# A change to a kernel

A Trainium2 kernel in raw Bass. Each change is traced through the code before it is run; then its result is given, and at the end why.

## The inputs

From the reference program:

~~~python
kernel_name = 'mk_perceiver_d2_seqx_r8_e46d29'
~~~

The reference program's inputs, by name, type and shape:

~~~text
x: float32 [64, 32, 128]
ctx_1024: float32 [64, 257, 128]
mask_Bx1x1xS2_fk0: float32 [64, 1, 1, 257]
mask_BxS2_bk0: bool [64, 257]
L0_xattn_Wq: float32 [128, 128]
L0_xattn_bq: float32 [128]
L0_xattn_Wk: float32 [128, 128]
L0_xattn_bk: float32 [128]
L0_xattn_Wv: float32 [128, 128]
L0_xattn_bv: float32 [128]
L0_xattn_Wo: float32 [128, 128]
L0_xattn_bo: float32 [128]
L0_attn_Wq: float32 [128, 128]
L0_attn_Wk: float32 [128, 64]
L0_attn_Wv: float32 [128, 64]
L0_attn_memory: float32 [64, 64]
L0_attn_memory_norm: float32 [64]
L0_attn_memory_weight: float32 [1]
L0_ffn_router_w: float32 [128, 8]
L0_ffn_router_b: float32 [8]
L0_ffn_w1: float32 [8, 128, 512]
L0_ffn_b1: float32 [8, 512]
L0_ffn_w2: float32 [8, 512, 128]
L0_ffn_b2: float32 [8, 128]
L1_xattn_Wq: float32 [128, 1024]
L1_xattn_Wkv: float32 [128, 2048]
L1_xattn_Wout: float32 [1024, 128]
L1_xattn_bout: float32 [128]
L1_xattn_g_media: float32 [128]
L1_xattn_b_media: float32 [128]
L1_xattn_g_latent: float32 [128]
L1_xattn_b_latent: float32 [128]
L1_attn_dw_w: float32 [128, 1, 4]
L1_attn_dw_b: float32 [128]
L1_attn_pw_w: float32 [128, 128]
L1_attn_pw_b: float32 [128]
L1_attn_ln1_g: float32 [128]
L1_attn_ln1_b: float32 [128]
L1_attn_f_w: float32 [384, 128]
L1_attn_f_b: float32 [384]
L1_attn_dp_w: float32 [128, 192]
L1_attn_ln2_g: float32 [128]
L1_attn_ln2_b: float32 [128]
L1_attn_mlp_w1: float32 [512, 128]
L1_attn_mlp_b1: float32 [512]
L1_attn_mlp_w2: float32 [128, 512]
L1_attn_mlp_b2: float32 [128]
L1_attn_ln3_g: float32 [128]
L1_attn_ln3_b: float32 [128]
L1_ffn_w_gate: float32 [512, 128]
L1_ffn_w_up: float32 [512, 128]
L1_ffn_w_down: float32 [128, 512]
~~~

## The kernel

This version passes the check below. Parts that the changes do not touch are left out, as marked.

~~~python
import concourse.bass as bass
from concourse import mybir
from contextlib import ExitStack
F32 = mybir.dt.float32
I32 = mybir.dt.int32
BF16 = mybir.dt.bfloat16
ALU = mybir.AluOpType
ACT = mybir.ActivationFunctionType
AXX = mybir.AxisListType.X
BATCH, LAT, D, CTX = 64, 32, 128, 257
TOK = BATCH * LAT
HEADS = 16
# ... lines 13 to 17 left out
class Core:
    def __init__(self, nc, ctx):
        self.nc, self.ctx = nc, ctx
        self.bank = ctx.enter_context(nc.psum_tensor("bank", [128, 8, CHUNK], F32))
        self.xT = self.sb("xT", [128, TOK])
        self.yT = self.sb("yT", [128, TOK])
        self.ident = self.sb("ident", [128, 128])
        self.mean_w = self.sb("mean_w", [128, 128])
        self.out = self.sb("rows_out", [128, TILES, 128])
        self.norm_sems = [self.sem(f"norm_{n}") for n in ("mean", "centred", "squared", "var", "log", "rstd", "scaled")]
        self.norms = 0
        self.rows_moved = self.sem("rows_moved")
        self.eps, self.eps_twice = self.sb("eps", [128, 1]), self.sb("eps_twice", [128, 1])
        self.spent, self.spent_sems = ExitStack(), []
    def sb(self, name, shape, dt=F32, ctx=None):
        return (ctx or self.ctx).enter_context(self.nc.sbuf_tensor(name, shape, dt))
    def sem(self, name):
        return self.ctx.enter_context(self.nc.semaphore(name))
    def stage_sem(self, name):
# ... lines 37 to 42 stand in the diff
    body(0, True, False)
    with eng.Fori(1, turns - 1) as i:
        body(i, False, False)
    body(turns - 1, False, True)
def unrolled(turns, body):
    for i in range(turns):
        body(i, i == 0, i == turns - 1)
class Weights:
    def __init__(self, core):
        def sb(prefix, shapes, dt=F32):
            return {n: core.sb(f"{prefix}_{n}", shape, dt) for n, shape in shapes.items()}
        square = [128, 128]
        self.a = sb("wa", {"wq": square, "wk": square, "wv": square, "wo": square, "bias": [128, 4], "bv": square})
        self.ctx_last, self.mask = core.sb("wa_ctx_last", [128, BATCH]), core.sb("wa_mask", [BATCH, CTX])
        self.low_dram = core.nc.dram_tensor("mask0_low", (BATCH, CTX), F32, kind="Internal").ap()
        self.vl_dram = core.nc.dram_tensor("values_last", (4, BATCH, 32), F32, kind="Internal").ap()
        self.edge_loaded, self.mask_loaded, self.mask_scaled, self.low_stored = (
            core.sem(f"wa_{n}") for n in ("edge_loaded", "mask_loaded", "mask_scaled", "low_stored"))
        self.b = sb("wb", {"wq": square, "wk": square, "wv": square, "mem": square, "norm_col": [128, 1], "gate": [128, 4]})
# ... lines 62 to 66 left out
    def load(self, sp, t):
# ... lines 68 to 71 left out
        sp.dma_start(self.a["bv"][:], t["L0_xattn_bv"].broadcast_to([128, 128])).then_inc(self.a_loaded, 16)
# ... lines 73 to 75 left out
    def load_b(self, sp, t):
# ... lines 77 to 83 left out
        sp.dma_start(self.b["gate"][:, 0:1], t["L0_attn_memory_weight"].broadcast_to([128, 1])).then_inc(self.b_loaded, 16)
    def load_rest(self, sp, t):
        sp.dma_start(self.c["router"][:], t["L0_ffn_router_w"]).then_inc(self.rest_loaded, 16)
        sp.dma_start(self.c["router_b"][:], t["L0_ffn_router_b"].broadcast_to([128, 8])).then_inc(self.rest_loaded, 16)
# ... lines 88 to 96 left out
def setup(core, t):
    nc = core.nc
    loaded, built = core.rows_moved, core.sem("const_built")
    with nc.Block() as block:
# ... lines 101 to 113 left out
        def _(pool):
            nc.gpsimd.memset(core.ident[:], 0.0).then_inc(built, 1)
            nc.gpsimd.memset(core.mean_w[:], 1.0 / D).then_inc(built, 1)
# ... lines 117 to 119 left out
            nc.gpsimd.affine_select(out=core.ident[:], in_=core.ident[:], compare_op=ALU.not_equal, fill=1.0,
                                    base=0, pattern=[[-1, 128]], channel_multiplier=1).then_inc(built, 1)
def layernorm(core, name, src, dst, gamma=None, beta=None, twice=False, room=None, fetch=None):
    nc = core.nc
    mean, var = core.bank[:, 0:4, :], core.bank[:, 4:8, :]
    with ExitStack() as own:
        sq, rstd = room or [core.sb(f"{name}_{n}", [128, TOK], ctx=own) for n in ("sq", "rstd")]
        mean_ready, centred, squared, var_ready, log_ready, rstd_ready, scaled = core.norm_sems
        before = core.norms * NCH
        core.norms += 1
        spent, spent_sems = core.spent, core.spent_sems
        core.spent, core.spent_sems = ExitStack(), []
        own.enter_context(spent)
        block = own.enter_context(nc.Block())
        @block.sync
        def _(sp):
            for handle in spent_sems:
                sp.sem_clear(handle)
            if fetch is not None:
                fetch(sp)
        @block.tensor
        def _(pe):
            for s in range(NCH + 1):
                if s < NCH:
                    nc.tensor.matmul(mean[:, s, :], core.mean_w[:], chunk(src, s), start=True, stop=True).then_inc(mean_ready, 1)
# ... lines 145 to 150 stand in the diff
                if s < NCH:
                    dve.wait_ge(mean_ready, before + s + 1)
                    nc.vector.tensor_tensor(chunk(dst, s), chunk(src, s), mean[:, s, :], ALU.subtract).then_inc(centred, 1)
                if s >= 2:
                    c = s - 2
                    dve.wait_ge(rstd_ready, before + c + 1)
                    nc.vector.tensor_tensor(chunk(dst, c), chunk(dst, c), chunk(rstd, c), ALU.mult).then_inc(scaled, 1)
                    if gamma is not None:
                        dve.wait_ge(scaled, before + c + 1)
                        nc.vector.tensor_scalar(chunk(dst, c), chunk(dst, c), gamma, beta, ALU.mult, ALU.add)
        @block.scalar
        def _(act):
            nc.scalar.preload_act_table_set("natural_log_exp_and_others")
            for s in range(NCH + 1):
                if s < NCH:
                    act.wait_ge(centred, before + s + 1)
                    nc.scalar.activation(chunk(sq, s), chunk(dst, s), ACT.Square).then_inc(squared, 1)
                if s >= 1:
# ... lines 169 to 172 left out
                    nc.scalar.activation(chunk(rstd, s - 1), chunk(rstd, s - 1), ACT.Exp, scale=-0.5).then_inc(rstd_ready, 1)
def cross_attention_0(core, t):
    nc = core.nc
    DH, GROUPS, RING = D // HEADS, 4, 4
    QUADS = BATCH // RING
    layernorm(core, "ln0", core.xT, core.yT)
    with ExitStack() as own:
# ... lines 180 to 187 left out
        kT, qb = sb("a_kT", [128, 2, CTX]), sb("a_qb", [128, 2, 4, LAT])
        v = sb("a_v", [128, 2, 2, 4, GROUPS, DH + 1])
        P, nmax = sb("a_p", [128, 2, GROUPS, CTX]), sb("a_nmax", [128, 2, GROUPS])
        pT = sb("a_pT", [128, 2, 2, GROUPS, 4, LAT])
# ... lines 192 to 194 left out
        S = [core.bank[:, g, 0:CTX] for g in range(GROUPS)]
        TP = [core.bank[:, 4 + k, :] for k in range(2)]
        KP, VP = core.bank[:, 6, 0:CTX], core.bank[:, 7, 0:256]
        OP = core.bank[:, 7, 256:256 + GROUPS * (DH + 1)].rearrange("p (g d) -> p g d", g=GROUPS)
# ... lines 199 to 202 left out
        s_made, masked, exp_made, edge_made = (sem(f"a_{n}") for n in ("s_made", "masked", "exp_made", "edge_made"))
        t_made, t_copied, o_made, o_kept = (sem(f"a_{n}") for n in ("t_made", "t_copied", "o_made", "o_kept"))
        inverted, scaled, turned, out_made = (sem(f"a_{n}") for n in ("inverted", "scaled", "turned", "out_made"))
        with nc.Block() as block:
            @block.gpsimd
            def _(pool):
                nc.gpsimd.memset(own_head[:], 1.0).then_inc(head_step, 1)
                nc.gpsimd.memset(v[:], 1.0).then_inc(ones_made, 1)
                step = 1
                for g in range(GROUPS):
                    rows = own_head[32 * g:32 * g + 32, :]
                    for base, by in ((0, 1), (DH - 1, -1)):
                        pool.wait_ge(head_step, step)
                        nc.gpsimd.affine_select(out=rows, in_=rows, compare_op=ALU.is_ge, fill=0.0, base=base,
                                                pattern=[[-DH * by, 4]], channel_multiplier=by).then_inc(head_step, 1)
                        step += 1
# ... lines 219 to 234 left out
        with nc.Block() as block:
            @block.sync
            def _(sp):
                def load(i, r, first=False):
# ... lines 239 to 242 left out
                    if not first:
                        sp.wait_ge(masked, (n - (RING - 1)) * GROUPS)
                    sp.dma_start(low[:, r, :], w.low_dram[bass.ds(n, 1), :].broadcast_to([128, CTX])).then_inc(low_loaded[r], 16)
# ... lines 246 to 253 left out
                for h in range(4):
                    sp.dma_start(vlast[32 * h:32 * h + 32].rearrange("p b g d -> p (b g d)"),
                                 w.vl_dram[h:h + 1].rearrange("h b e -> h (b e)").broadcast_to([32, BATCH * 32])).then_inc(vl_loaded, 16)
# ... lines 257 to 267 left out
            def _(pool):
                def queries(i, r, first=False):
# ... lines 270 to 272 left out
                    rows = qT[:, bass.ds(n * LAT, LAT)].unsqueeze(1).broadcast_to([128, 4, LAT])
                    heads = own_head[:].unsqueeze(2).broadcast_to([128, 4, LAT])
                    nc.gpsimd.tensor_tensor(qb[:, r % 2], rows, heads, ALU.mult).then_inc(qb_made, 1)
                def edges(i, r, first):
                    n = i * RING + r
                    pool.wait_ge(exp_made, (n + 1) * GROUPS)
# ... lines 279 to 281 left out
                    nc.gpsimd.tensor_tensor(edge[:, r % 2, :, 0:DH], vlast[:, bass.ds(n, 1)].rearrange("p a g d -> p (a g) d"),
                                            probs.broadcast_to([128, GROUPS, DH]), ALU.mult)
# ... lines 284 to 294 left out
            def _(pe):
# ... lines 296 to 301 left out
                def values(i, r, first=False):
                    n = i * RING + r
                    if not first:
                        pe.wait_ge(o_kept, n - 1)
                    for k in range(2):
                        ins = nc.tensor.matmul(VP[:, 128 * k:128 * k + 128], ctT[:, r % RING, 128 * k:128 * k + 128], wv[:], start=True, stop=True)
                    ins.then_inc(v_made, 1)
                def scores(i, r, first=False):
# ... lines 310 to 312 left out
                    if not first:
                        pe.wait_ge(masked, n * GROUPS)
# ... lines 315 to 317 left out
                def transposes(i, r, first=False):
                    n = i * RING + r
                    pe.wait_ge(exp_made, (n + 1) * GROUPS)
                    if not first:
                        pe.wait_ge(t_copied, n * 2)
                    for k in range(2):
                        for g in range(GROUPS):
                            ins = nc.tensor.transpose(TP[k][:, 128 * g:128 * g + 128], P[:, r % 2, g, 128 * k:128 * k + 128], core.ident[:])
# ... lines 326 to 338 left out
                def body(i, first, last):
                    for r in range(RING):
# ... lines 341 to 347 left out
                        if not (last and r == RING - 1):
                            values(i, r + 1, first and r == 0)
                keys(0, 0, True)
                values(0, 0, True)
# ... lines 352 to 356 left out
            def _(act):
                def exponential(i, r, g):
                    n = i * RING + r
                    act.wait_ge(masked, n * GROUPS + (g + 1))
                    nc.scalar.activation(P[:, r % 2, g, :], P[:, r % 2, g, :], ACT.Exp, bias=nmax[:, r % 2, g:g + 1], scale=-1.0).then_inc(exp_made, 1)
                def transposed(i, r, k, first):
                    n = i * RING + r
                    act.wait_ge(t_made, n * 2 + (k + 1))
                    if not (first and r < 2):
                        act.wait_ge(o_made, n - 1)
                    nc.scalar.activation(pT[:, r % 2, k].rearrange("p g h q -> p (g h q)"), TP[k], ACT.Copy).then_inc(t_copied, 1)
                def body(i, first, last):
                    for r in range(RING):
                        ahead = not (last and r == RING - 1)
                        if ahead:
                            for g in range(2):
                                exponential(i, r + 1, g)
                        for k in range(2):
                            transposed(i, r, k, first)
                        if ahead:
                            for g in range(2, GROUPS):
                                exponential(i, r + 1, g)
                for g in range(GROUPS):
                    exponential(0, 0, g)
                peeled(act, QUADS, body)
            @block.vector
            def _(dve):
                def mask(i, r, first=False):
# ... lines 385 to 389 left out
                    for g in range(GROUPS):
                        dve.wait_ge(s_made, n * GROUPS + (g + 1))
                        nc.vector.nop(nofuse=True)
                        nc.vector.tensor_tensor_reduce(P[:, r % 2, g, :], S[g], low[:, r % RING, :], -1.0, 3.4e38, ALU.add, ALU.min,
                                                       accum_out=nmax[:, r % 2, g:g + 1]).then_inc(masked, 1)
# ... lines 395 to 400 left out
                def values(i, r, first=False):
                    n = i * RING + r
                    dve.wait_ge(v_made, n + 1)
                    if not first:
                        dve.wait_ge(o_made, n - 1)
                    nc.vector.tensor_tensor(v[:, r % 2, :, :, :, 0:DH].rearrange("p k h g d -> p k (h g) d"), VP.rearrange("p (k h d) -> p k h d", k=2, d=DH),
                                            bv[:].rearrange("p (h d) -> p h d", d=DH).unsqueeze(1).broadcast_to([128, 2, HEADS, DH]), ALU.add).then_inc(v_copied, 1)
# ... lines 408 to 414 left out
                def divide(i, r):
# ... lines 416 to 419 left out
                    nc.vector.tensor_tensor(orow[:, bass.ds(n, 1)].rearrange("p a g d -> p (a g) d"), osum[:, :, 0:DH], orecip[:].unsqueeze(2).broadcast_to([128, GROUPS, DH]), ALU.mult).then_inc(scaled, 1)
                def body(i, first, last):
                    for r in range(RING):
# ... lines 423 to 430 left out
                        if not (last and r == RING - 1):
                            values(i, r + 1, first and r == 0)
# ... lines 433 to 435 left out
                values(0, 0, True)
# ... lines 437 to 454 left out
def memory_attention_0(core, t):
    nc = core.nc
    DH, KV = 8, 64
    GROUPS = BATCH // 4
    layernorm(core, "ln1", core.xT, core.yT)
    with ExitStack() as own:
# ... lines 461 to 471 left out
        with nc.Block() as block:
            @block.gpsimd
            def _(pool):
                step = 0
                def select(m, base, pattern, by):
                    nonlocal step
                    pool.wait_ge(mask_step, step)
                    nc.gpsimd.affine_select(out=m, in_=m, compare_op=ALU.is_ge, fill=0.0, base=base, pattern=pattern,
                                            channel_multiplier=by).then_inc(mask_step, 1)
                    step += 1
# ... lines 482 to 484 left out
                step = 3
                pool.wait_ge(mask_step, step)
                nc.gpsimd.affine_select(out=place[:], in_=place[:], compare_op=ALU.not_equal, fill=1.0, base=0,
                                        pattern=[[-2, TILES], [-1, 2], [0, KV]], channel_multiplier=1).then_inc(mask_step, 1)
                step += 1
# ... lines 490 to 521 left out
            def _(act):
                act.wait_ge(w_loaded, 128)
                act.wait_ge(gate_step, 2)
                nc.scalar.activation(gate[:, 1:2], gate[:, 0:1], ACT.Exp, scale=-1.0).then_inc(gate_step, 1)
        with ExitStack() as loop:
            sb = lambda n, s, dt=F32: core.sb(n, s, dt, loop)
            qb = sb("b_qb", [128, 2, 4, 4, LAT])
            kb = sb("b_kb", [128, 2, 4, 4, LAT])
            yg = sb("b_yg", [128, 2, 4, 4, LAT])
            vb = sb("b_vb", [128, 2, 4, 128])
            p = sb("b_p", [128, 2, 4, 4, LAT])
            pT = sb("b_pT", [128, 2, 4, 128])
            top, total, rtotal = (sb(f"b_{n}", [128, 2, 16]) for n in ("top", "total", "rtotal"))
            odiag = sb("b_odiag", [128, 2, 4, 4, LAT])
            S = [core.bank[:, n, :].rearrange("p (c k) -> p c k", k=LAT) for n in (0, 1)]
            TP, OP, VP = (core.bank[:, n, :].rearrange("p (b k) -> p b k", b=4) for n in (2, 3, 4))
            qb_made, yg_made, vb_cleared, v_made, v_copied, s_made = (sem(f"b_{n}") for n in ("qb_made", "yg_made", "vb_cleared", "v_made", "v_copied", "s_made"))
            top_made, shifted, exp_made, summed, recip, normed = (sem(f"b_{n}") for n in ("top_made", "shifted", "exp_made", "summed", "recip", "normed"))
# ... lines 540 to 552 left out
            def _(pool):
                def body(i, first, last):
                    for j in range(2):
# ... lines 556 to 560 left out
                        for g in range(4):
                            nc.gpsimd.tensor_tensor(kb[:, j, :, g, :], keys, key_scale[:, g:g + 1].unsqueeze(2).broadcast_to([128, 4, LAT]), ALU.mult)
                            ins = nc.gpsimd.tensor_tensor(qb[:, j, :, g, :], queries, own_head[:, g:g + 1].unsqueeze(2).broadcast_to([128, 4, LAT]), ALU.mult)
                        ins.then_inc(qb_made, 1)
                nc.gpsimd.memset(vb[:], 0.0).then_inc(vb_cleared, 1)
                unrolled(GROUPS // 2, body)
            @block.tensor
            def _(pe):
                def transposes(i, j, first=False):
# ... lines 570 to 573 left out
                    for b in range(4):
                        ins = nc.tensor.transpose(TP[:, b, :], p[:, j % 2, b].rearrange("p c k -> p (c k)"), core.ident[:])
# ... lines 576 to 585 left out
                def output(i, j, first=False):
# ... lines 587 to 591 left out
                    for b in range(4):
                        ins = nc.tensor.matmul(OP[:, b, :], vb[:, j % 2, b, :], pT[:, j % 2, b, :], start=True, stop=True)
                    ins.then_inc(o_made, 1)
                def values(i, j, first):
                    n = i * 2 + j
                    if not (first and j == 0):
                        pe.wait_ge(v_copied, n)
                    pe.wait_ge(yg_made, n + 1)
                    for b in range(4):
                        ins = nc.tensor.matmul(VP[:, b, :], yg[:, j, b].rearrange("p r q -> p (r q)"), wv[:], start=True, stop=True)
                    ins.then_inc(v_made, 1)
                    retrieve(n)
                def retrieve(n):
                    c = due(n, 2)
                    if c is not None:
                        pe.wait_ge(elu_made, c + 1)
                        if c:
                            pe.wait_ge(num_kept, c)
                            pe.wait_ge(turned_kept, c)
                        nc.tensor.matmul(NUM, mem[:], chunk(high, c), start=True, stop=True)
                        for m in range(4):
                            ins = nc.tensor.matmul(DEN[:, 2 * m:2 * m + 2], high[:, 512 * c + 128 * m:512 * c + 128 * m + 128], norm[:], start=True, stop=True)
                        ins.then_inc(num_made, 1)
                    c = due(n, 3)
                    if c is not None:
                        pe.wait_ge(inverted, c + 1)
                        nc.tensor.transpose(TURNED, inverse[:], core.ident[:]).then_inc(turned, 1)
                    c = due(n, 5)
                    if c is not None:
                        pe.wait_ge(turned_kept, c + 1)
                        if c:
                            pe.wait_ge(weighed, c)
                        for m in range(4):
                            ins = nc.tensor.matmul(SPREAD[:, 128 * m:128 * m + 128], place[0:8, m].rearrange("r s d -> r (s d)"), inverse_t[:], start=True, stop=True)
                        ins.then_inc(spread, 1)
                def body(i, first, last):
                    for j in range(2):
# ... lines 629 to 633 left out
                        values(i, j, first)
# ... lines 635 to 638 left out
                values(1, 0, False)
                transposes(1, -1)
                scores(1, 1, False)
                output(1, -1)
                values(1, 1, False)
                for i in range(2, GROUPS // 2):
                    body(i, False, False)
                for j in (-2, -1):
                    transposes(GROUPS // 2, j)
                    output(GROUPS // 2, j)
            @block.scalar
            def _(act):
                def transposed(i, j):
                    act.wait_ge(t_made, i * 2 + j + 1)
                    nc.scalar.activation(pT[:, j % 2], TP, ACT.Copy).then_inc(t_copied, 1)
                def masked(i, j, first=False):
                    act.wait_ge(o_made, i * 2 + j + 1)
                    if not first:
                        act.wait_ge(o_copied, i * 2 + j - 1)
                    for h in range(4):
                        ins = nc.scalar.activation(odiag[:, j % 2, :, h, :], OP[:, :, 32 * h:32 * h + 32], ACT.Copy, scale=own_head[:, h:h + 1])
# ... lines 660 to 677 stand in the diff
                        nc.scalar.activation(chunk(high, c), chunk(qT, c), ACT.Relu).then_inc(relu_made, 1)
                        act.wait_ge(clipped, c + 1)
                        nc.scalar.activation(chunk(low, c), chunk(low, c), ACT.Exp).then_inc(expd, 1)
                    c = due(n, 3)
                    if c is not None:
                        act.wait_ge(num_made, c + 1)
                        act.wait_ge(elu_made, c + 1)
                        nc.scalar.activation(chunk(low, c), NUM, ACT.Copy).then_inc(num_kept, 1)
                    c = due(n, 4)
                    if c is not None:
                        act.wait_ge(turned, c + 1)
# ... lines 689 to 718 stand in the diff
                    n = i * 2 + j
                    dve.wait_ge(s_made, n + 1)
                    nc.vector.tensor_reduce(top[:, j], S[j], AXX, ALU.max).then_inc(top_made, 1)
                    dve.wait_ge(top_made, n + 1)
                    nc.vector.tensor_tensor(p[:, j].rearrange("p b c k -> p (b c) k"), S[j], top[:, j].unsqueeze(2).broadcast_to([128, 16, LAT]),
                                            ALU.subtract).then_inc(shifted, 1)
                def normalise(i, j):
                    n, jj = i * 2 + j, j % 2
                    probs = p[:, jj].rearrange("p b c k -> p (b c) k")
                    dve.wait_ge(exp_made, n + 1)
                    nc.vector.tensor_reduce(total[:, jj], probs, AXX, ALU.add).then_inc(summed, 1)
                    dve.wait_ge(summed, n + 1)
                    nc.vector.reciprocal(rtotal[:, jj], total[:, jj]).then_inc(recip, 1)
                    dve.wait_ge(recip, n + 1)
                    nc.vector.tensor_tensor(probs, probs, rtotal[:, jj].unsqueeze(2).broadcast_to([128, 16, LAT]), ALU.mult).then_inc(normed, 1)
                def output(i, j):
                    n = i * 2 + j
                    dve.wait_ge(o_masked, n + 1)
                    nc.vector.tensor_reduce(aT[:, bass.ds(n * 128, 128)].rearrange("p (b q) -> p b q", b=4),
                                            odiag[:, j % 2].rearrange("p b h q -> p b q h"), AXX, ALU.add).then_inc(o_copied, 1)
                def retrieve(n):
                    c = due(n, 0)
                    if c is not None:
                        nc.vector.tensor_scalar(chunk(low, c), chunk(qT, c), 0.0, None, ALU.min).then_inc(clipped, 1)
                    c = due(n, 1)
                    if c is not None:
                        dve.wait_ge(relu_made, c + 1)
                        dve.wait_ge(expd, c + 1)
                        nc.vector.scalar_tensor_tensor(chunk(high, c), chunk(low, c), -1.0, chunk(high, c), ALU.add, ALU.add).then_inc(elu_made, 1)
                    c = due(n, 3)
                    if c is not None:
                        dve.wait_ge(num_made, c + 1)
                        if c:
                            dve.wait_ge(turned, c)
                        nc.vector.reciprocal(inverse[:], DEN).then_inc(inverted, 1)
                    c = due(n, 6)
                    if c is not None:
                        dve.wait_ge(num_kept, c + 1)
                        dve.wait_ge(spread, c + 1)
                        nc.vector.tensor_tensor(chunk(low, c), chunk(low, c), SPREAD, ALU.mult).then_inc(weighed, 1)
                        dve.wait_ge(weighed, c + 1)
                        nc.vector.scalar_tensor_tensor(chunk(core.xT, c), chunk(low, c), gate[:, 2:3], chunk(core.xT, c), ALU.mult, ALU.add).then_inc(chain, 1)
# ... lines 761 to 764 left out
                def body(i, outputs):
                    for j in range(2):
# ... lines 767 to 771 left out
                        retrieve(i * 2 + j)
# ... lines 773 to 783 left out
class Context:
    RING = 6
    def __init__(self, core, own):
        sb = lambda n, s, dt=F32: core.sb(n, s, dt, own)
        self.keyT = sb("x_keyT", [128, BATCH, CTX + LAT])
# ... lines 789 to 793 left out
        self.mask8, self.low = sb("x_mask8", [BATCH, CTX + LAT], mybir.dt.uint8), sb("x_low", [BATCH, CTX + LAT])
        self.low_dram = core.nc.dram_tensor("mask1_low", (BATCH, CTX + LAT), F32, kind="Internal").ap()
# ... lines 796 to 802 left out
def experts_0(core, t, cx):
    nc = core.nc
    E, HID, KCH, CHOICES = 8, 512, 4, 2
# ... lines 806 to 813 left out
    with ExitStack() as own:
# ... lines 815 to 832 left out
        taken = 44 * (CTX + LAT)
# ... lines 834 to 848 left out
        whole, parts128, ones, before = (scratch(128) for _ in range(4))
# ... lines 850 to 856 left out
        assert taken <= BATCH * (CTX + LAT)
        at_row = core.yT[:].bitcast(BF16).rearrange("p (n r) -> p n r", r=128)
        wide = lambda v: v.unsqueeze(2).broadcast_to([128, TILES, E])
# ... lines 860 to 871 left out
        def fetch(sp):
# ... lines 873 to 876 left out
            sp.dma_start(cx.media[:].rearrange("p n d -> p (n d)"), t["L1_xattn_media"].broadcast_to([128, 256])).then_inc(affine_loaded, 16)
# ... lines 878 to 887 left out
        top_made, exp_made, gates_made, diagonals = (sem(f"c_{n}") for n in ("top_made", "exp_made", "gates_made", "diagonals"))
# ... lines 889 to 931 left out
        def _(pool):
# ... lines 933 to 956 left out
            nc.gpsimd.tensor_tensor(digits[:, :, 0, :], in_tile, whole[:, 0:PAIRS].unsqueeze(2).broadcast_to([128, PAIRS, SLOTS + 1]),
# ... lines 958 to 969 left out
        def _(pe):
# ... lines 971 to 978 left out
            def turn_x(s):
# ... lines 980 to 982 left out
                nc.tensor.transpose(XT[s % 2][:, 0:128], xs[:, s % DEEP, :], core.ident[:]).then_inc(x_turned, 1)
# ... lines 984 to 999 left out
            def turn(u):
# ... lines 1001 to 1004 left out
                for m in range(tiles):
                    ins = nc.tensor.transpose(TC[u % 2][:, 128 * m:128 * m + rows], ct[0:rows, slot_of(u), m, :], core.ident[0:rows, 0:rows])
# ... lines 1007 to 1011 left out
            for m in range(TILES):
                ins = nc.tensor.transpose(core.bank[:, 4 + m // 4, 128 * (m % 4):128 * (m % 4) + 128], core.yT[:, 128 * m:128 * m + 128], core.ident[:])
                if m % 4 == 3:
                    ins.then_inc(rows_turned, 1)
            pe.wait_ge(prod_loaded, 64)
            pe.wait_ge(gate_step, 1)
            products(0, (wqT, wkT))
            pe.wait_ge(chosen_made, 1)
            pe.wait_ge(before_made, 2)
            pe.wait_ge(rows_kept, 2)
            nc.tensor.matmul(COUNT, core.mean_w[:], keep.rearrange("p m e -> p e m"), start=True, stop=True)
            nc.tensor.matmul(RANK, before, keep.rearrange("p m e -> p e m"), start=True, stop=True).then_inc(counted, 1)
            pe.wait_ge(product_kept, 2)
            products(1, (wvT, wout))
            pe.wait_ge(low_digits, 1)
            pe.wait_ge(high_digits, 1)
            for n in range(PAIRS):
                if n % 8 == 0:
                    pe.wait_ge(at_row_made, n // 8 + 1)
                ins = nc.tensor.matmul(FOUND, at_row[:, n, :], digits[:, n].rearrange("p two s -> p (two s)"), start=(n == 0), stop=(n == PAIRS - 1))
# ... lines 1032 to 1037 stand in the diff
            at = {}
            turn_x(0)
            for s in range(SLOTS + 1):
                if s % 4 == 0 and s < SLOTS:
                    _, values = nc.values_load_multi_w_load_instructions(weight_at[0:1, s:s + 4], engines=(mybir.EngineType.PE,), min_val=0, max_val=(E - 1) * WIDTH)
                    at.update(zip(range(s, s + 4), values))
                if s + 1 < SLOTS:
                    turn_x(s + 1)
                if s < SLOTS:
                    up(s)
                if 3 <= s <= UNITS + 3:
                    turn(s - 3)
                if s >= 1:
                    down(s - 1, at[s - 1])
            pe.wait_ge(y_kept, SLOTS)
            pe.wait_ge(last_cols_made, 1)
            for n in range(4):
                nc.tensor.matmul(core.bank[0:BATCH, n, :], cx.last_cols[:], cx.wvo[:, 4 * n:4 * n + 4, :].rearrange("p h d -> p (h d)"),
# ... lines 1056 to 1061 stand in the diff
                    for k in range(CHOICES):
                        ins = nc.tensor.matmul(core.bank[:, 4 + c, 128 * m:128 * m + 128], parts[:, c, k, m, :], mats[:, TILES * k + 4 * c + m, :],
                                               start=(k == 0), stop=(k == CHOICES - 1))
                ins.then_inc(mixed, 1)
        @block.scalar
        def _(act):
            def keep_product(n):
                dst, scale = ((cx.wqk, HEAD ** -0.5), (cx.wvo, 1.0))[n]
                act.wait_ge(product_made, n + 1)
                for odd in range(2):
                    out = dst[:].rearrange("p (m two) d -> p two m d", two=2)[:, odd]
                    src = core.bank[:, 2 * odd:2 * odd + 2, :].rearrange("p b (m d) -> p (b m) d", d=128)
                    nc.scalar.activation(out, src, ACT.Copy, scale=scale).then_inc(product_kept, 1)
            def relu(s):
                act.wait_ge(up_made, s + 1)
                if s >= 2:
                    act.wait_ge(down_made, s - 1)
                for k in range(KCH):
                    nc.scalar.activation(hs[:, s % 2, k, :], UP[s % 2][:, 128 * k:128 * k + 128], ACT.Relu,
                                         bias=w1[:, s % 3, HID + k:HID + k + 1]).then_inc(relu_made, 1)
            def copy_x(s):
# ... lines 1083 to 1085 left out
                nc.scalar.activation(xsT[:, s % 2, :], XT[s % 2][:, 0:128], ACT.Copy).then_inc(x_kept, 1)
            def root(u):
# ... lines 1088 to 1092 left out
                nc.scalar.activation(rstd[0:rows, at, 0:tiles], rstd[0:rows, at, 0:tiles], ACT.Exp, scale=-0.5).then_inc(rooted, 1)
            def keep_keys(u):
                act.wait_ge(turned, u + 1)
                if u == LAST:
                    keys, src = cx.keyT[:, :, CTX + LAT - 1], TC[u % 2][:, 0:BATCH]
# ... lines 1098 to 1101 left out
                if u == LAST:
                    nc.scalar.activation(cx.last_cols[:], src, ACT.Copy, scale=cx.affine[:, 0:1]).then_inc(last_cols_made, 1)
            for c in range(NCH):
                act.wait_ge(rows_turned, c + 1)
                nc.scalar.activation(y_rows[:, 4 * c:4 * c + 4, :].rearrange("p m d -> p (m d)"), core.bank[:, 4 + c, :], ACT.Copy).then_inc(rows_kept, 1)
# ... lines 1107 to 1110 left out
            nc.scalar.activation(digits[:, :, 1, :], in_tile, ACT.Copy, scale=order[:, 0:1]).then_inc(low_digits, 1)
            act.wait_ge(top_made, 1)
            nc.scalar.activation(gate_exp[:], gate_exp[:], ACT.Exp).then_inc(exp_made, 1)
# ... lines 1114 to 1125 left out
            for n in range(4):
                act.wait_ge(last_made, n + 1)
                nc.scalar.activation(last_rows[:, 512 * n:512 * n + 512], core.bank[0:BATCH, n, :], ACT.Copy).then_inc(last_kept, 1)
        @block.vector
        def _(dve):
            v = nc.vector
            step = 0
            def then(ins):
                nonlocal step
                ins.then_inc(gate_step, 1)
                step += 1
                dve.wait_ge(gate_step, step)
# ... lines 1138 to 1168 left out
            then(v.tensor_tensor(logit, LG.rearrange("p (m e) -> p m e", e=E), router_b[:].unsqueeze(1).broadcast_to([128, TILES, E]), ALU.add))
# ... lines 1170 to 1187 left out
            then(v.tensor_tensor(over, count.unsqueeze(2).broadcast_to([128, E, TILES]), whole[:, 0:TILES].unsqueeze(1).broadcast_to([128, E, TILES]), ALU.is_gt))
# ... lines 1189 to 1193 left out
            then(v.tensor_tensor(place, place, pad.unsqueeze(2).broadcast_to([128, E, TILES]), ALU.add))
# ... lines 1195 to 1200 left out
            v.tensor_tensor(in_tile, tile_of.unsqueeze(2).broadcast_to([128, PAIRS, SLOTS + 1]),
                            whole[:, 0:SLOTS + 1].unsqueeze(1).broadcast_to([128, PAIRS, SLOTS + 1]), ALU.is_equal).then_inc(shared, 1)
            then(v.tensor_tensor(row_of, spot, tile_of, ALU.subtract))
            dve.wait_ge(rows_kept, NCH)
            for j in range(4):
                v.tensor_tensor(at_row[:, 8 * j:8 * j + 8, :], row_of[:, 8 * j:8 * j + 8].unsqueeze(2).broadcast_to([128, 8, 128]),
                                parts128.unsqueeze(1).broadcast_to([128, 8, 128]), ALU.is_equal).then_inc(at_row_made, 1)
            then(v.tensor_tensor(begun[0:1, :, 0:E - 1], whole[0:1, 0:40].unsqueeze(2).broadcast_to([1, 40, E - 1]),
                                 first_tile[0:1, 1:E].unsqueeze(1).broadcast_to([1, 40, E - 1]), ALU.is_ge))
# ... lines 1210 to 1221 left out
            dve.wait_ge(exp_made, 1)
# ... lines 1223 to 1229 left out
            def load_places(s):
                _, values = nc.values_load_multi_w_load_instructions(weight_at[0:1, s:s + 4], engines=(mybir.EngineType.DVE,), min_val=0, max_val=(E - 1) * WIDTH)
                at.update(zip(range(s, s + 4), values))
            load_places(0)
            copy_weights(0, at[0])
            for s in range(SLOTS + 1):
# ... lines 1236 to 1245 left out
                if UNITS + 3 <= s < UNITS + 7:
# ... lines 1247 to 1250 left out
                    v.tensor_tensor(mats[:, 8 * j:8 * j + 8, :], core.ident[:].unsqueeze(1).broadcast_to([128, 8, 128]),
                                    gate[:].rearrange("p k m -> p (k m)")[:, 8 * j:8 * j + 8].unsqueeze(2).broadcast_to([128, 8, 128]), ALU.mult).then_inc(diagonals, 1)
# ... lines 1253 to 1257 left out
def cross_attention_1(core, t, cx):
    nc = core.nc
    KEYS, BLOCKS = CTX + LAT, 9
    GROUPS = 4
# ... lines 1262 to 1264 left out
    with ExitStack() as own:
# ... lines 1266 to 1272 left out
        q = sb("d_q", [128, 2, 4, HEADS, LAT])
# ... lines 1274 to 1277 left out
        a, latent_part, context_part = sb("d_a", [128, 2, HEADS, 4, LAT]), *(sb(f"d_{n}_part", [128, 4, 128]) for n in ("latent", "context"))
        S = [core.bank[:, n, 0:KEYS] for n in (0, 1)]
# ... lines 1280 to 1287 left out
        s_made, max_made, exp_made, recip, normed, turned = (sem(f"d_{n}") for n in ("s_made", "max_made", "exp_made", "recip", "normed", "turned"))
        o_made, o_copied, out_made, out_added = (sem(f"d_{n}") for n in ("o_made", "o_copied", "out_made", "out_added"))
        a_made = sem("d_a_made")
        with nc.Block() as block:
            @block.sync
            def _(sp):
                def mask(i, b, first=False):
# ... lines 1295 to 1297 left out
                    sp.dma_start(low[:, b % 4, :], cx.low_dram[bass.ds(n, 1), :].broadcast_to([128, KEYS])).then_inc(low_loaded[b % 4], 16)
# ... lines 1299 to 1330 left out
            def _(pool):
                def normalise(i, u):
# ... lines 1333 to 1337 left out
                    nc.gpsimd.tensor_tensor(p, p, rtotal[:, b % 2, g:g + 1].broadcast_to([128, EDGE]), ALU.mult).then_inc(normed, 1)
                def last_keys(n):
# ... lines 1340 to 1343 left out
                    nc.gpsimd.tensor_tensor(lasts[:, group % 2, b, at:at + 4].unsqueeze(2), P[:, b % 2, :, EDGE:KEYS], rtotal[:, b % 2, :].unsqueeze(2), ALU.mult).then_inc(lasts_made, 1)
# ... lines 1345 to 1363 left out
            def _(pe):
# ... lines 1365 to 1420 left out
                for m in range(TILES):
                    ins = nc.tensor.transpose(core.bank[:, 2 + m // 4, 128 * (m % 4):128 * (m % 4) + 128], latT[:, 128 * m:128 * m + 128], core.ident[:])
# ... lines 1423 to 1435 left out
            def _(act):
                def queries(i, b):
# ... lines 1438 to 1442 left out
                    nc.scalar.activation(q[:, ahead % 2, :, 4 * r:4 * r + 4, :].rearrange("p b h q -> p h b q"),
                                         Q.rearrange("p (h b q) -> p h b q", h=4, b=4), ACT.Copy).then_inc(q_copied, 1)
                def exponential(i, u):
                    b, g = divmod(u, GROUPS)
                    act.wait_ge(max_made, i * UNITS + (u + 1))
                    p = P[:, b % 2, g, 0:KEYS]
                    nc.scalar.activation(p, p, ACT.Exp, bias=nmax[:, b % 2, g:g + 1], scale=-1.0,
                                         accum_out=total[:, b % 2, g:g + 1]).then_inc(exp_made, 1)
                def means(i, b):
# ... lines 1452 to 1456 left out
                    nc.scalar.activation(context_part[:], core.bank[:, 2:6, 0:128], ACT.Copy, scale=affine[:, 0:1]).then_inc(o_copied, 1)
                def body(i, first, last):
                    for b in range(EIGHT):
                        for g in range(GROUPS):
                            exponential(i, b * GROUPS + g)
# ... lines 1462 to 1470 left out
            def _(dve):
# ... lines 1472 to 1481 left out
                def invert(i, u):
                    b, g = divmod(u, GROUPS)
                    dve.wait_ge(exp_made, i * UNITS + (u + 1))
# ... lines 1485 to 1512 left out
                for c in range(NCH):
                    dve.wait_ge(lat_turned, c + 1)
                    nc.vector.tensor_tensor(lat_rows[:, 4 * c:4 * c + 4, :], core.bank[:, 2 + c, :].rearrange("p (m d) -> p m d", m=4),
                                            cx.media[:, 1, :].unsqueeze(1).broadcast_to([128, 4, 128]), ALU.subtract).then_inc(lat_kept, 1)
# ... lines 1517 to 1527 left out
def recurrent_1(core, t, z):
# ... lines 1529 to 1533 left out
    core.spent, core.spent_sems = ExitStack(), []
    with ExitStack() as own:
# ... lines 1536 to 1541 left out
        sq, rstd, both = sb("e_sq", [128, TOK]), sb("e_rstd", [128, TOK]), sb("e_both", [128, TOK])
# ... lines 1543 to 1552 left out
        f_made, sig_made, step, mixed, scanned, dp_made, dp_added = (
            sem(f"e_{n}") for n in ("f_made", "sig_made", "step", "mixed", "scanned", "dp_made", "dp_added"))
# ... lines 1555 to 1564 left out
        def _(pe):
            def mean(src, c, out):
                nc.tensor.matmul(out, core.mean_w[:], chunk(src, c), start=True, stop=True).then_inc(mean_made, 1)
            def var(norm, c, out):
                pe.wait_ge(squared, norm + c + 1)
                nc.tensor.matmul(out, core.mean_w[:], chunk(sq, c), start=True, stop=True).then_inc(var_made, 1)
            def pointwise(c):
                pe.wait_ge(tap, K)
                pe.wait_ge(shaped, c + 1)
                out, src = (m.rearrange("p (b t) -> p b t", t=LAT) for m in (BACK[c], chunk(hT, c)))
                nc.tensor.matmul(BACK[c], taps[:, 0, :], chunk(hT, c), start=True, stop=False)
                for k in range(1, K):
                    ins = nc.tensor.matmul(out[:, :, k:], taps[:, k, :], src[:, :, :LAT - k], start=False, stop=(k == K - 1))
# ... lines 1578 to 1662 left out
            nc.tensor.matmul(SUM[3][:, 0:3], core.mean_w[:], z.wmean[:], start=True, stop=True).then_inc(z.wmean_made, 1)
# ... lines 1664 to 1674 left out
        def _(act):
# ... lines 1676 to 1678 left out
            def root(norm, c, out):
# ... lines 1680 to 1684 left out
                nc.scalar.activation(chunk(rstd, c), chunk(rstd, c), ACT.Exp, scale=-0.5).then_inc(root_made, 1)
                if norm == ALONE:
                    act.wait_ge(both_logged, c + 1)
                    nc.scalar.activation(chunk(both, c), chunk(both, c), ACT.Exp, scale=-0.5).then_inc(both_made, 1)
# ... lines 1689 to 1761 left out
        def _(dve):
            v = nc.vector
            steps = 0
            def then(ins):
                nonlocal steps
                ins.then_inc(step, 1)
                steps += 1
                dve.wait_ge(step, steps)
# ... lines 1770 to 1784 left out
            def scan(pair, part):
                h = part // 2
                k_, n_, c_, s_ = (m[:, pair, part, :] for m in (kept, new, cand, seq))
                first_k, first_n = (m.rearrange("p (b t) -> p b t", t=LAT)[:, :, 0:1] for m in (k_, n_))
# ... lines 1789 to 1865 left out
def quantised_ffn_1(core, t, z):
# ... lines 1867 to 1871 left out
    with ExitStack() as own:
# ... lines 1873 to 1884 left out
        y_turned, x_turned, x_kept, measured, q_scaled, q_rounded, q_made, q_turned, xq_kept, consts, step, scales_made = (
            sem(f"f_{n}") for n in ("y_turned", "x_turned", "x_kept", "measured", "q_scaled", "q_rounded", "q_made", "q_turned", "xq_kept", "consts", "step", "scales_made"))
# ... lines 1887 to 1890 left out
        def _(pe):
            def turn_rows(src, c, out, done):
                for m in range(4):
                    ins = nc.tensor.transpose(out[:, 128 * m:128 * m + 128], src[:, 512 * c + 128 * m:512 * c + 128 * m + 128], core.ident[:])
                ins.then_inc(done, 1)
            def turn_quantised(c):
                pe.wait_ge(q_made, c + 1)
                for m in range(4):
                    ins = nc.tensor.transpose(Y[c][:, 128 * m:128 * m + 128], q[:, c, m, :], core.ident[:])
# ... lines 1900 to 1910 left out
            def turn(n):
# ... lines 1912 to 1914 left out
                for k in range(KCH):
                    ins = nc.tensor.transpose(T[n % 2][:, 128 * k:128 * k + 128], h[:, n % RING, 128 * k:128 * k + 128], core.ident[:])
# ... lines 1917 to 1941 left out
        def _(act):
            def keep_rows(c):
                act.wait_ge(x_turned, c + 1)
                nc.scalar.activation(core.out[:, 4 * c:4 * c + 4, :].rearrange("p m d -> p (m d)"), X[c], ACT.Copy).then_inc(x_kept, 1)
            def keep_quantised(c):
                act.wait_ge(q_turned, c + 1)
                nc.scalar.activation(chunk(xqT, c), Y[c], ACT.Copy).then_inc(xq_kept, 1)
# ... lines 1949 to 1996 left out
        def _(dve):
            v = nc.vector
            steps = 0
            def then(ins):
                nonlocal steps
                ins.then_inc(step, 1)
                steps += 1
                dve.wait_ge(step, steps)
            def scale_rows(c):
# ... lines 2006 to 2012 left out
                v.tensor_tensor(q[:, c], rows, inv[:, cols].unsqueeze(2).broadcast_to([128, 4, 128]), ALU.mult).then_inc(q_scaled, 1)
# ... lines 2014 to 2020 left out
            def scale(pair):
# ... lines 2022 to 2028 left out
                v.tensor_scalar(sd[:, cols], most[:, cols], wdown[:, 0:1], None, ALU.mult).then_inc(step, 1)
            def finish(n):
                dve.wait_ge(d_made, n + 1)
                if n % 2 == 0:
                    dve.wait_ge(step, steps + n // 2 + 1)
# ... lines 2034 to 2053 left out
        core = Core(nc, ctx)
        core.weights = Weights(core)
# ... lines 2056 to 2071 left out
def layouts(inputs):
# ... lines 2073 to 2091 left out
    put["L0_ffn_w"] = np.concatenate([a["L0_ffn_w1"].transpose(1, 0, 2),
                                      a["L0_ffn_b1"].reshape(8, 4, 128).transpose(2, 0, 1),
                                      a["L0_ffn_w2"].reshape(8, 4, 128, 128).transpose(2, 0, 1, 3).reshape(128, 8, 512),
                                      np.broadcast_to(a["L0_ffn_b2"][None], (128, 8, 128))], axis=2).reshape(128, -1)
# ... lines 2096 to 2113 left out
    put["mask1"] = np.concatenate([m[:, :256].reshape(BATCH, 32, 8).transpose(0, 2, 1).reshape(BATCH, 256), np.zeros((BATCH, LAT), m.dtype), m[:, 256:]], axis=1)
    return {k: np.ascontiguousarray(v) for k, v in put.items()}
def kernel(**inputs):
# ... lines 2117 to 2125 left out
    return np.ascontiguousarray(r.results[0]["out_rows"]).reshape(BATCH, LAT, D)
~~~

## The check

Each version is built for the chip and then run in the instruction-level simulator with its race detector on. The run must end, and the outputs must be finite and agree with the reference within bounds. A version can fail by a data race, a semaphore race, a deadlock, NaN or inf, wrong values, a read of memory that it has not written, or a refusal by the build. The simulator fills memory that was never written with NaN and refuses most reads of bytes that still belong to an earlier tile.

## Change 1, to the kernel above

~~~diff
--- before.py
+++ after.py
@@ -37,6 +37,9 @@
         handle = self.spent.enter_context(self.nc.semaphore(name))
         self.spent_sems.append(handle)
         return handle
+def occupied(core, bank, turns):
+    for _ in range(turns):
+        core.nc.tensor.matmul(core.bank[:, bank, 0:128], core.mean_w[:], core.ident[:], start=True, stop=True)
 def chunk(t, c):
     return t[:, c * CHUNK:(c + 1) * CHUNK]
 def peeled(eng, turns, body):
@@ -145,6 +148,7 @@
                 if s >= 1:
                     pe.wait_ge(squared, before + s)
                     nc.tensor.matmul(var[:, s - 1, :], core.mean_w[:], chunk(sq, s - 1), start=True, stop=True).then_inc(var_ready, 1)
+            occupied(core, 0, 10)
         @block.vector
         def _(dve):
             for s in range(NCH + 2):
@@ -660,18 +664,18 @@
                     ins.then_inc(o_masked, 1)
                 def exponential(i, j):
                     act.wait_ge(shifted, i * 2 + j + 1)
-                    nc.scalar.activation(p[:, j], p[:, j], ACT.Exp).then_inc(exp_made, 1)
+                    nc.scalar.activation(p[:, j % 2], p[:, j % 2], ACT.Exp).then_inc(exp_made, 1)
                 def values(i, j):
                     act.wait_ge(v_made, i * 2 + j + 1)
                     for g in range(4):
                         rows = slice(32 * g, 32 * g + 32)
-                        ins = nc.scalar.activation(vb[rows, j, :, rows], VP[rows, :, rows], ACT.Copy)
+                        ins = nc.scalar.activation(vb[rows, j % 2, :, rows], VP[rows, :, rows], ACT.Copy)
                     ins.then_inc(v_copied, 1)
                 def tokens(i, j, first=False):
                     if not first:
                         act.wait_ge(v_made, i * 2 + j - 1)
                     feats = core.yT[:, bass.ds((i * 2 + j) * 128, 128)].rearrange("p (b q) -> p b q", b=4)
-                    nc.scalar.activation(yg[:, j], feats.unsqueeze(2).broadcast_to([128, 4, 4, LAT]), ACT.Copy).then_inc(yg_made, 1)
+                    nc.scalar.activation(yg[:, j % 2], feats.unsqueeze(2).broadcast_to([128, 4, 4, LAT]), ACT.Copy).then_inc(yg_made, 1)
                 def retrieve(n):
                     c = due(n, 0)
                     if c is not None:
@@ -689,30 +693,24 @@
                         if c:
                             act.wait_ge(spread, c)
                         nc.scalar.activation(inverse_t[:], TURNED, ACT.Copy).then_inc(turned_kept, 1)
+                def step(n):
+                    if n >= 2:
+                        transposed(0, n - 2)
+                    if n >= 1:
+                        values(0, n - 1)
+                    tokens(0, n, n < 2)
+                    exponential(0, n)
+                    if n >= 2:
+                        masked(0, n - 2, n < 4)
+                    retrieve(n)
                 act.wait_ge(vb_cleared, 1)
-                for j in range(2):
-                    tokens(0, j, True)
-                    exponential(0, j)
-                    values(0, j)
-                    retrieve(j)
-                for j in range(2):
-                    tokens(1, j)
-                    transposed(1, j - 2)
-                    exponential(1, j)
-                    masked(1, j - 2, True)
-                    values(1, j)
-                    retrieve(2 + j)
-                for i in range(2, GROUPS // 2):
-                    for j in range(2):
-                        tokens(i, j)
-                        transposed(i, j - 2)
-                        exponential(i, j)
-                        masked(i, j - 2)
-                        values(i, j)
-                        retrieve(i * 2 + j)
-                for j in (-2, -1):
-                    transposed(GROUPS // 2, j)
-                    masked(GROUPS // 2, j)
+                for n in range(GROUPS):
+                    step(n)
+                transposed(0, GROUPS - 2)
+                values(0, GROUPS - 1)
+                masked(0, GROUPS - 2)
+                transposed(0, GROUPS - 1)
+                masked(0, GROUPS - 1)
             @block.vector
             def _(dve):
                 def shift(i, j):
@@ -1032,6 +1030,7 @@
             ins.then_inc(found_made, 1)
             pe.wait_ge(product_kept, 4)
             pe.wait_ge(rows_kept, NCH)
+            occupied(core, 0, 9)
             pe.wait_ge(found_kept, 1)
             pe.wait_ge(weights_made, 1)
             pe.wait_ge(we_loaded, E * 16)
@@ -1056,6 +1055,7 @@
                                  start=True, stop=True).then_inc(last_made, 1)
             pe.wait_ge(diagonals, 4)
             pe.wait_ge(kept, UNITS + 1)
+            occupied(core, 4, 10)
             for c in range(NCH):
                 pe.wait_ge(parts_loaded[c], CHOICES * 16)
                 for m in range(4):
~~~

### Trace

1. Inventory.
- New helper `occupied(core, bank, turns)`: fp32 matmuls of `core.mean_w` and `core.ident` into columns 0:128 of a bank, with no increment.
- `layernorm`: `occupied(core, 0, 10)` at the end of the PE stream (bank 0).
- `memory_attention_0`, Act: `p`, `vb` and `yg` indexed by `j % 2`. The loop becomes `step(n)` for n = 0..15 plus a tail. Semaphores are `t_copied`, `v_copied`, `yg_made`, `exp_made`, `o_masked`, and those of `retrieve`.
- `experts_0`, PE: `occupied(core, 0, 9)` before `found_kept`, and `occupied(core, 4, 10)` before the mixing matmuls.

2. Operands of `occupied`. Output is [128, 128] fp32, 512 bytes inside one bank, and both operands are fp32 SBUF [128, 128]. `mean_w` and `ident` are written by Pool in `setup`, in a block that closes before any layernorm; `layernorm` reads `mean_w` there with no wait of its own, and `ident` comes from the same Pool stream and block. Both live in `core.ctx`, so neither is freed. The operands are legal and written.

3. Bank 0 in `layernorm`. Can DVE still be reading `mean[:, 0, :]`? PE's last trip is s = 4 and waits `squared >= before + 4`. The fourth Square waited `centred >= before + 4`, which is the DVE subtract of chunk 3, itself behind the chunk 0 subtract. All four mean reads are complete. Act's remaining work reads `var`, banks 4 to 7. DVE's remaining work is on SBUF. The matmuls share bank 0 only with earlier PE writes, and the Trainium skill's TensorE page states that matmuls complete in program order. The next block begins after this one closes, the same boundary that orders the un-incremented gamma `tensor_scalar`.

4. Act indexing. `step(n)` calls everything with i = 0 and j = n, n - 1 or n - 2, so `i * 2 + j` is that same index. `p[:, n % 2]` matches DVE's `p[:, j]` with j = n % 2. `yg[:, n % 2]` matches PE's `yg[:, j]`. `masked` and `transposed` already used `j % 2`; n-2 keeps the parity of n. First flags: `tokens` for n < 2 as before; `masked` for m = n-2 < 2, as the old `masked(1, j - 2, True)`.

5. New Act order at n: transposed(n-2), values(n-1), tokens(n), exponential(n), masked(n-2), retrieve(n). Could `values(n-1)` overwrite `vb` while PE output(n-3) reads it? The old values(n) stood behind masked(n-2). Now values(n-1) stands behind masked(n-3) of step n-1, whose wait is `o_made >= n - 2`, exactly output(n-3).
- n = 1, 2: values(0) and values(1) write fresh slots, after `vb_cleared`.
- n = 3: values(2) writes slot 0; masked(0) in step 2 waited `o_made >= 1`.
- n = 9: values(8), slot 0, reader output(6); masked(6) in step 8 waited `o_made >= 7`.
- Tail: values(15), slot 1, reader output(13); masked(13) in step 15 waited `o_made >= 14`.

The slots are free each time.

6. `pT` reuse: transposed(n-2) writes the slot output(n-4) read. masked(n-4) in step n-2 waited `o_made >= n - 3`. In the tail, transposed(14) stands behind masked(12) and transposed(15) behind masked(13). `yg`: tokens(n) waits `v_made >= n - 1`, which is PE values(n-2), the last reader of that slot. `odiag`: `o_copied >= m - 1` is kept. `VP`: PE values(n) waits `v_copied >= n`, which is Act values(n-1).

7. Does PE output(m) see `vb` filled? Its wait lines are left out. By Act order, values(m) is in step m+1 and transposed(m) in step m+2, so a wait on `t_copied` covers it. For m = 15 the tail is transposed(14), values(15), masked(14), transposed(15), so `v_copied` = 16 precedes `t_copied` = 16. For m < 15, PE values(m+1) has also waited `v_copied >= m + 1`.

8. Deadlock, main ring. The printed PE order from n = 2 is transposes(n-2), scores(n), output(n-2), values(n) with retrieve(n); part of the body is left out.
- n = 0: tokens(0) gives `yg_made` 1, PE values(0) gives `v_made` 1, and exponential(0) needs only scores and shift.
- n = 1: values(0) needs `v_made >= 1`, already possible without tokens(1). Then tokens(1) frees PE values(1), which needs `v_copied >= 1`, just given.
- n = 2: transposed(0) needs PE transposes(0), which follows PE values(1) and its retrieve, plus normed(0) from exponential(0). values(1) needs `v_made >= 2`. tokens(2) needs `v_made >= 1`. masked(0) needs output(0), which needs transposed(0).
- n = 8: transposed(6) needs PE to be past values(7); that needs `v_copied >= 7` from values(6) in step 7 and `yg_made >= 8` from tokens(7).
- Tail: PE values(15) needs `v_copied` 15 (step 15) and `yg_made` 16 (step 15). Then transposes(14), transposed(14), values(15), output(14), masked(14), transposes(15), transposed(15), output(15), masked(15).

No wait points forward.

9. Deadlock through `retrieve`. Act retrieve(n) now precedes Act values(n), so nothing it waits for may need `v_copied >= n + 1`. Offset 0 waits `clipped` from DVE retrieve(n). Offset 3 waits `num_made` from PE retrieve at offset 2, slot n-1. Offset 4 waits `turned` from PE offset 3, slot n-1, and `spread` of the previous chunk. PE slot n-1 needs `v_copied >= n - 1` only. PE offset 3 needs `inverted` from DVE retrieve(n-1). PE offset 5 needs `turned_kept` from Act retrieve(n-1). DVE's printed waits are on `s_made`, `exp_made`, `o_masked` and retrieve semaphores, never on `v_copied`. The relative Act order of exponential(n), masked(n-2), retrieve(n) is unchanged. The chain closes.

10. Did removing `v_made >= n + 1` before retrieve(n) uncover a race? Retrieve writes `high`, `low` and `inverse_t`, while values touches `VP` (bank 4) and `vb`. In-place Exp of `low` waits `clipped`; the `NUM` copy waits `elu_made`; `inverse_t` waits `spread >= c`. PE rewrites NUM only after `num_kept` and `turned_kept`, and SPREAD only after `weighed`. Each pair has its own semaphore. Where `high` and `low` are allocated is left out.

11. `occupied(core, 0, 9)` in `experts_0`. Products occupy banks 0 to 3, read by `keep_product`; `product_kept >= 4` covers both products. It runs before `found_kept`, so is FOUND in bank 0? Its definition is left out. PE issues the FOUND matmuls after `products(1, ...)` and before `product_kept >= 4`, so no printed PE wait on `product_kept` would guard banks 0 to 3 against the reads of product 1. `at_row_made` does imply `rows_kept >= NCH`, which frees banks 4 to 7. COUNT and RANK are issued when only `chosen_made`, `before_made` and `rows_kept >= 2` are added, with product 0 perhaps unread, which points to bank 4 or 5. FOUND is very probably above bank 3. A residual doubt stays, since Act might keep product 1 before `low_digits`. LG is behind `gate_step >= 1`, its DVE read.

12. `occupied(core, 4, 10)`. Waits before it are `y_kept >= SLOTS`, `last_cols_made`, `diagonals >= 4`, `kept >= UNITS + 1`. Turns run u = 0..UNITS, which is UNITS + 1 of them, so with `last_cols_made` the TC reads are covered. The mixing matmul that follows writes bank 4 with only `parts_loaded[0]` added, a DMA count. `start=(k == 0)` overwrites the filler. The Act copies under way read banks 0 to 3 at partitions 0:64.

13. Weighing. The riskiest new access by printed lines is Act writing `vb` one step late, closed by masked(n-3)'s `o_made` wait. The only open point is FOUND's bank, and the printed wait order argues against bank 0. The added matmuls change no kept value, and the reordered Act stream keeps every count. The forecast is that the version passes.

Verdict before the run: it passes the check (chance of passing: 85 in 100).

### Result

The version passed the check. It also gave the right result on a Trainium2 chip.

## Why change 1 passed

A near version failed with a data race:

~~~text
PsumBankConflict: PSUM bank conflict (core 0): Activation READ(bank) and the earlier PE WRITE(bank) both use PSUM bank 0, partitions 0-31, and nothing orders them: the earlier instruction is PE instruction #3973 and engine Activation is only synchronized with PE instructions through #3963.
Prior Instruction I-6249 :  PE Matmult out=[dt.float32@bank_set:[[4096, 128], [1, 128]]] in=[dt.float32@ident_set:[[128, 128], [1, 128]], dt.float32@mean_w_set:[[128, 128], [1, 128]]] start_tensor_calc=True stop_tensor_calc=True tile_size=(128, 128) tile_position=(0, 0) 
[cut]
~~~

From that version to this one:

~~~diff
--- before.py
+++ after.py
@@ -1056,5 +1056,5 @@
             pe.wait_ge(diagonals, 4)
             pe.wait_ge(kept, UNITS + 1)
-            occupied(core, 0, 28)
+            occupied(core, 4, 10)
             for c in range(NCH):
                 pe.wait_ge(parts_loaded[c], CHOICES * 16)
~~~

The easiest place to break was the filler before the mixing matmuls. Act may still be copying `core.bank[0:BATCH, n, :]`, banks 0 to 3, each copy gated by `act.wait_ge(last_made, n + 1)`. No printed PE wait there is on `last_kept`.

The near version had `occupied(core, 0, 28)` at that point. `last_made` releases the bank 0 copy but says nothing of later PE writes. The message fits: Activation READ and PE WRITE in bank 0, with `mean_w_set` and `ident_set` as operands, and Act synchronized only through #3963 while the write is #3973. The copy with n = 0 is the likely reader; the message does not name it.

`occupied(core, 4, 10)` moves the write out of those banks. It stands after `pe.wait_ge(kept, UNITS + 1)`. The next real matmul also writes `core.bank[:, 4 + c, ...]` at c = 0, with only the `parts_loaded[0]` wait between. Its `start=(k == 0)` overwrites the filler's result.

The deciding rule is the PSUM page's: two engines on one bank and quadrant need ordering, whatever the addresses. The message applies it. The near version on the chip: not run.

The trace in hindsight. The forecast was right. Step 12 decided it: it gave the waits before the filler, the following bank 4 write, and "The Act copies under way read banks 0 to 3 at partitions 0:64", the pair the near version hit. No step's conclusion is false; step 9's list of DVE's printed waits leaves out `top_made`, `summed` and `recip`, which DVE increments itself, so its point stands.

Step 13 ranked the late `vb` write as riskiest; the near failure lay in the filler's bank instead. Step 11 guessed FOUND's bank; the passing race check settles that the bank 0 filler there meets no unordered access. Step 7 rested on left-out waits of PE output, step 8 partly on the left-out PE body, and step 12 on the left-out banks of `TC`; the pass supports all three.

To carry over. When filler matmuls are added to keep PE busy, list the other engines' reads still pending in the chosen PSUM bank at that point; a semaphore that released a reader for an earlier matmul does not order it with the filler.
